# A change to a kernel

A Trainium2 kernel in raw Bass. Each change is traced through the code before it is run; then its result is given, and at the end why.

## The inputs

From the reference program:

~~~python
kernel_name = 'mk_xattn_ffn_d4_seqx_r8_6cdb69'
~~~

The reference program's inputs, by name, type and shape:

~~~text
x: float32 [64, 64, 128]
ctx_2048: float32 [64, 64, 256]
mask_BxS2_fk1: float32 [64, 64]
mask_BxS2_if0: int32 [64, 64]
L0_xattn_W_src: float32 [256, 256]
L0_xattn_b_src: float32 [256]
L0_xattn_W_tgt: float32 [128, 128]
L0_xattn_b_tgt: float32 [128]
L0_xattn_W_out: float32 [128, 256]
L0_xattn_b_out: float32 [128]
L0_ffn_w_router: float32 [128, 8]
L0_ffn_b_router: float32 [8]
L0_ffn_w1: float32 [8, 128, 512]
L0_ffn_b1: float32 [8, 512]
L0_ffn_w2: float32 [8, 512, 128]
L0_ffn_b2: float32 [8, 128]
L1_xattn_Wq: float32 [128, 1024]
L1_xattn_Wkv: float32 [256, 2048]
L1_xattn_null_kv: float32 [2, 64]
L1_xattn_Wout: float32 [1024, 128]
L1_xattn_ln_scale: float32 [128]
L1_xattn_ln_bias: float32 [128]
L1_ffn_Wg: float32 [128, 8]
L1_ffn_W1: float32 [8, 128, 176]
L1_ffn_W2: float32 [8, 128, 176]
L1_ffn_W3: float32 [8, 176, 128]
L1_ffn_Ws1: float32 [128, 352]
L1_ffn_Ws2: float32 [128, 352]
L1_ffn_Ws3: float32 [352, 128]
L2_xattn_W_in: float32 [128, 128]
L2_xattn_b_in: float32 [128]
L2_xattn_g_res: float32 [128]
L2_xattn_g_init: float32 [256]
L2_ffn_router_w: float32 [8, 128]
L2_ffn_router_b: float32 [8]
L2_ffn_gate_w: float32 [8, 128, 256]
L2_ffn_up_w: float32 [8, 128, 256]
L2_ffn_down_w: float32 [8, 256, 128]
L3_xattn_w_qkv: float32 [384, 128]
L3_xattn_w_proj: float32 [128, 128]
L3_xattn_b_proj: float32 [128]
L3_ffn_Wr: float32 [128, 8]
L3_ffn_br: float32 [8]
L3_ffn_W1: float32 [8, 128, 256]
L3_ffn_b1: float32 [8, 256]
L3_ffn_W2: float32 [8, 256, 128]
L3_ffn_b2: float32 [8, 128]
~~~

## The kernel

This version passes the check below. Parts that the changes do not touch are left out, as marked.

~~~python
from contextlib import ExitStack
import concourse.bass as bass
import numpy as np
from concourse import mybir
F32 = mybir.dt.float32
BF16 = mybir.dt.bfloat16
I32 = mybir.dt.int32
ALU = mybir.AluOpType
ACT = mybir.ActivationFunctionType
AX = mybir.AxisListType.X
P = 128
B, S, D, CTX = 64, 64, 128, 256
TILES = B * S // P
GT = 4
GROUPS = TILES // GT
# ... lines 16 to 22 stand in the diff
                 for engine in by_engine for name in by_engine[engine]}
        self.done = named
        self.semaphores = {engine: [named[name] for name in by_engine[engine]] for engine in by_engine}
        self.values = {name: HEADROOM for name in named}
    def at(self):
        return dict(self.values)
    def phase_ends(self, counts, default):
        for name in self.values:
            self.values[name] += counts.get(name, default)
class Link:
    def __init__(self, eng, semaphore, value):
        self.eng, self.semaphore, self.value = eng, semaphore, value
    def __call__(self, instruction):
        self.value = self.value + 1
        instruction.then_inc(self.semaphore, 1)
        self.eng.wait_ge(self.semaphore, self.value)
class Core:
    def __init__(self, nc, ctx):
        self.nc, self.ctx = nc, ctx
        self.x = self.sb("x_tok", [P, TILES, D])
        self.mean_var = self.sb("mean_var", [P, TILES, 2])
        self.rstd = self.sb("rstd", [P, TILES])
        self.ident = self.sb("ident", [P, P])
        self.ctx_loads = 0
    def sb(self, name, shape, dt=F32):
        return self.ctx.enter_context(self.nc.sbuf_tensor(name, shape, dt))
# ... lines 49 to 72 left out
    return isinstance(g, int) and g in which
def experts_phase(core, cfg, io, loaded, out=None):
    nc = core.nc
    n, per = cfg.chunks, cfg.per
    done, at = core.expert_signals.done, core.expert_signals.at()
    with ExitStack() as local:
        def sb(name, shape, dt=F32):
            return local.enter_context(nc.sbuf_tensor(f"{cfg.tag}_{name}", shape, dt))
        def pb(name, shape):
            return local.enter_context(nc.psum_tensor(f"{cfg.tag}_{name}", shape, F32))
        xn = sb("xn", [P, 2, GT, D])
        xt = sb("xt", [P, 2, GN])
# ... lines 85 to 102 left out
        stats = sb("stats", [P, GT, 6])
        mv = sb("mv", [P, GT, 2])
# ... lines 105 to 107 left out
        y_ps = pb("y_ps", [P, GN])
# ... lines 109 to 111 left out
        def _(pe):
            def turn_x(g, buf):
                pe.wait_ge(done["normed"], at["normed"] + g + 1)
                pe.wait_ge(done["x_updated"], at["x_updated"] + g - 2)
                for t in range(GT):
                    mm = nc.tensor.transpose(side[:, t * P:(t + 1) * P], xn[:, buf, t, :], core.ident[:, :])
                mm.then_inc(done["x_turned"], 1)
            def logits(g, buf):
                pe.wait_ge(done["xt_ready"], at["xt_ready"] + g + 1)
# ... lines 121 to 138 left out
            def project(g, buf, c):
                k = g * n + c
                pe.wait_ge(done["activated"], at["activated"] + k - 1)
                nc.tensor.matmul(g_ps[:, c % 2, :], io["w_in"][:, c * P:(c + 1) * P], xt[:, buf, :],
                                 start=True, stop=True).then_inc(done["projected"], 1)
# ... lines 144 to 189 left out
        def _(act_eng):
            def xt_out(g, buf):
                act_eng.wait_ge(done["x_turned"], at["x_turned"] + g + 1)
                nc.scalar.activation(xt[:, buf, :], side[:, :], ACT.Copy).then_inc(done["xt_ready"], 1)
# ... lines 194 to 234 left out
        def _(dve):
# ... lines 236 to 238 left out
            def norm(g, buf):
# ... lines 240 to 320 left out
            def weight(g, c):
# ... lines 322 to 324 left out
                if cfg.gated:
                    dve.wait_ge(done["up_projected"], at["up_projected"] + k + 1)
                    dve.wait_ge(done["weighted"], at["weighted"] + k)
                    V.tensor_tensor(prod[:, :], got, u_ps[:, c % 2, :], ALU.mult).then_inc(done["gated"], 1)
# ... lines 329 to 349 left out
            V.tensor_scalar(std[:, :], core.mean_var[:, :, 1], LN_EPS, None, ALU.add).then_inc(done["std_in"], 1)
# ... lines 351 to 355 left out
            V.reciprocal(core.rstd[:, :], std[:, :]).then_inc(done["rstd"], 1)
            dve.wait_ge(done["rstd"], at["rstd"] + 1)
# ... lines 358 to 375 left out
    counts = {"projected": GROUPS * n, "activated": GROUPS * n, "weighted": GROUPS * n, "summed": GROUPS * n,
              "spread": GROUPS * cfg.spreads, "route_step": GROUPS * cfg.route_steps,
              "update_step": GROUPS * UPDATE_STEPS, "std_in": 1, "std": 1, "rstd": 1, "cleared": 1,
# ... lines 379 to 381 left out
EXPERT_SIGNALS = {
    "PE": ("x_turned", "logits", "w_turned", "y_turned", "projected", "up_projected", "spread", "summed"),
    "ACT": ("xt_ready", "fn_ready", "y_out", "activated", "std"),
    "DVE": ("normed", "routed", "parts_ready", "x_updated", "gated", "weighted", "std_in", "rstd",
# ... lines 386 to 388 left out
HD0 = D // H0
PAIRS0 = H0 // 2
MASKED = -1e30
def over_tiles(eng, body):
    body(0, 0, 0)
    body(1, 1, 0)
    with eng.Fori(1, TILES // 2 - 1) as pair:
        body(pair * 2, 0, pair)
        body(pair * 2 + 1, 1, pair)
    body(TILES - 2, 0, TILES // 2 - 1)
    body(TILES - 1, 1, TILES // 2 - 1)
# ... lines 400 to 405 stand in the diff
    done, at = core.attention_signals.done, core.attention_signals.at()
    ctx_dram = core.dram["ctx_t"]
    k0 = core.ctx_loads
    def body(j, buf, pair):
        sp.wait_ge(done["v_projected"], at["v_projected"] + j - 1)
        src = ctx_dram[:, bass.ds(j, 1), :, :].rearrange("p j h t -> p (j h) t")
        if copies == 1:
            sp.dma_start(bufs[:, buf, :, :], src).then_inc(core.ctx_in[buf], 16)
            return
        src = src.rearrange("p h (b s) -> p (h b) s", b=2)
        for i in range(copies):
            sp.dma_start(bufs[:, buf, :, i, :], src).then_inc(core.ctx_in[buf], 16)
    over_tiles(sp, body)
    core.ctx_loads = k0 + copies * TILES // 2
def new_rstd(core, std, act_eng=None, dve=None):
    nc, done, at = core.nc, core.attention_signals.done, core.attention_signals.at()
# ... lines 422 to 424 left out
    if dve is not None:
        nc.vector.tensor_scalar(std[:, :], core.mean_var[:, :, 1], LN_EPS, None, ALU.add)\
            .then_inc(done["std_in"], 1)
        dve.wait_ge(done["std"], at["std"] + 1)
        nc.vector.reciprocal(core.rstd[:, :], std[:, :]).then_inc(done["rstd"], 1)
        dve.wait_ge(done["rstd"], at["rstd"] + 1)
def add_to_x(core, dve, link, j, result, stats, mv):
    V = core.nc.vector
    xj = core.x[:, bass.ds(j, 1), :]
# ... lines 434 to 438 left out
    V.tensor_copy(core.mean_var[:, bass.ds(j, 1), :], mv[:, :].unsqueeze(1))\
        .then_inc(core.attention_signals.done["updated"], 1)
ADD_STEPS = 3
# ... lines 442 to 450 left out
def l0_attention(core, io, loaded, out=None):
    nc = core.nc
    done, at = core.attention_signals.done, core.attention_signals.at()
    scale = float(HD0) ** -0.5
    with ExitStack() as local:
        def sb(name, shape, dt=F32):
            return local.enter_context(nc.sbuf_tensor("l0a_" + name, shape, dt))
        def pb(name, shape):
            return local.enter_context(nc.psum_tensor("l0a_" + name, shape, F32))
        ctx_sb = sb("ctx", [P, 2, 4, 2, S])
        mask_q = sb("mask_q", [P, B * S])
        mask_k = sb("mask_k", [P, TILES, S])
        xn = sb("xn", [P, 2, D])
        xt = sb("xt", [P, 2, P])
# ... lines 465 to 468 left out
        probs = sb("probs", [P, H0, S])
        top = sb("top", [P, H0])
        pt = sb("pt", [P, PAIRS0, P])
        o_sb = sb("o_sb", [P, H0, HD0])
        inv = sb("inv", [P, H0])
        ot = sb("ot", [P, P])
        ones = sb("ones", [1, P])
        std = sb("std", [P, TILES])
        stats = sb("stats", [P, 6])
        mv = sb("mv", [P, 2])
# ... lines 479 to 483 left out
        o_ps = pb("o_ps", [P, 512])
        ot_ps = pb("ot_ps", [P, 512])
        y_ps = pb("y_ps", [P, 512])
        o_view = o_ps[:, 0:H0 * (HD0 + 1)].rearrange("p (h d) -> p h d", d=HD0 + 1)
        ctx_base = core.ctx_loads
# ... lines 489 to 491 left out
        def _(sp):
            sp.dma_start(mask_q[:, :], core.dram["mask"].rearrange("b s -> (b s)").unsqueeze(0)
                         .broadcast_to([P, B * S])).then_inc(masks_in, 16)
            for b in range(2):
                keys = core.dram["mask"].rearrange("(j b) s -> b j s", b=2)[b:b + 1, :, :]
# ... lines 497 to 500 left out
        def _(pe):
            mmul = nc.tensor.matmul
            def turn_x(j, buf):
                pe.wait_ge(done["normed"], at["normed"] + j + 1)
                pe.wait_ge(done["xt_ready"], at["xt_ready"] + j)
                nc.tensor.transpose(x_ps[:, 0:P], xn[:, buf, :], core.ident[:, :]).then_inc(done["x_turned"], 1)
            def project(j, buf, pair):
                pe.wait_ge(done["xt_ready"], at["xt_ready"] + j + 1)
                pe.wait_ge(done["proj_read"], at["proj_read"] + j)
                pe.wait_ge(core.ctx_in[buf], (pair * 2 + ctx_base + 2) * 16)
# ... lines 511 to 514 left out
                mm.then_inc(done["projected"], 1)
                pe.wait_ge(done["v_ready"], at["v_ready"] + j)
# ... lines 517 to 522 left out
            def scores(j):
                pe.wait_ge(done["proj_read"], at["proj_read"] + j + 1)
                pe.wait_ge(done["s_read"], at["s_read"] + j)
                for b in range(2):
                    mm = mmul(s_ps[b * S:(b + 1) * S, :, :], qt[:, b * S:(b + 1) * S], k_diag[:, b, :, :],
                              start=True, stop=True)
                mm.then_inc(done["scored"], 1)
            def turn_p(j):
                pe.wait_ge(done["exped"], at["exped"] + j + 1)
                pe.wait_ge(done["pt_ready"], at["pt_ready"] + j)
                for c in range(PAIRS0):
                    mm = nc.tensor.transpose(pt_ps[:, c, :], probs[:, 2 * c:2 * c + 2, :], core.ident[:, :])
                mm.then_inc(done["p_turned"], 1)
            def weigh_v(j, buf):
                pe.wait_ge(done["pt_ready"], at["pt_ready"] + j + 1)
                pe.wait_ge(done["v_ready"], at["v_ready"] + j + 1)
                pe.wait_ge(done["o_ready"], at["o_ready"] + j)
# ... lines 540 to 543 left out
                mm.then_inc(done["pv_done"], 1)
            def turn_o(j):
                pe.wait_ge(done["o_ready"], at["o_ready"] + j + 1)
                pe.wait_ge(done["ot_ready"], at["ot_ready"] + j)
                nc.tensor.transpose(ot_ps[:, 0:P], o_sb[:, :, :], core.ident[:, :]).then_inc(done["o_turned"], 1)
            def final(j, buf):
                pe.wait_ge(done["ot_ready"], at["ot_ready"] + j + 1)
                pe.wait_ge(done["updated"], at["updated"] + j)
                mmul(y_ps[:, 0:D], xt[:, buf, :], io["w_o"][:, 0, :], start=True, stop=False)
                mmul(y_ps[:, 0:D], ot[:, :], io["w_o"][:, 1, :], start=False, stop=False)
                mmul(y_ps[:, 0:D], ones[:, :], io["b_o"], start=False, stop=True).then_inc(done["final"], 1)
# ... lines 555 to 575 left out
        def _(act_eng):
            A = nc.scalar
            def xt_out(j, buf):
                act_eng.wait_ge(done["x_turned"], at["x_turned"] + j + 1)
                act_eng.wait_ge(done["final"], at["final"] + j - 1)
                A.activation(xt[:, buf, :], x_ps[:, 0:P], ACT.Copy).then_inc(done["xt_ready"], 1)
            def v_out(j, buf):
                act_eng.wait_ge(done["v_projected"], at["v_projected"] + j + 1)
                act_eng.wait_ge(done["pv_done"], at["pv_done"] + j - 1)
                for b in range(2):
                    for h in range(2):
                        rows = slice(h * S, (h + 1) * S)
                        src = v_ps[rows, b * P:(b + 1) * P].rearrange("p (c h d) -> p c h d", h=2, d=HD0)
                        ins = A.activation(v_diag[rows, buf, b, :, h, 0:HD0], src[:, :, h, :], ACT.Copy)
                ins.then_inc(done["v_ready"], 1)
            def pt_out(j):
                act_eng.wait_ge(done["p_turned"], at["p_turned"] + j + 1)
                act_eng.wait_ge(done["pv_done"], at["pv_done"] + j)
                A.activation(pt[:, :, :], pt_ps[:, :, :], ACT.Copy).then_inc(done["pt_ready"], 1)
            def ot_out(j):
                act_eng.wait_ge(done["o_turned"], at["o_turned"] + j + 1)
                act_eng.wait_ge(done["final"], at["final"] + j)
                A.activation(ot[:, :], ot_ps[:, 0:P], ACT.Identity, bias=io["b_v"]).then_inc(done["ot_ready"], 1)
            def exps(j):
                act_eng.wait_ge(done["shifted"], at["shifted"] + j + 1)
                act_eng.wait_ge(done["p_turned"], at["p_turned"] + j)
                A.activation(probs[:, :, :], s_sb[:, :, :], ACT.Exp, scale=scale).then_inc(done["exped"], 1)
# ... lines 603 to 620 left out
        def _(dve):
            V = nc.vector
            def norm(j, buf):
                dve.wait_ge(done["x_turned"], at["x_turned"] + j - 1)
                V.tensor_scalar(xn[:, buf, :], core.x[:, bass.ds(j, 1), :], core.mean_var[:, bass.ds(j, 1), 0],
                                core.rstd[:, bass.ds(j, 1)], ALU.subtract, ALU.mult).then_inc(done["normed"], 1)
            def qk_out(j):
# ... lines 628 to 632 left out
                for b in range(2):
                    keys = qk_ps[:, P + b * S:P + (b + 1) * S].unsqueeze(1).broadcast_to([P, H0, S])
                    ins = V.scalar_tensor_tensor(k_diag[:, b, :, :], keys, io["b_k"], head, ALU.add, ALU.mult)
                ins.then_inc(done["proj_read"], 1)
            def soften(j):
# ... lines 638 to 646 left out
            def scale_o(j):
# ... lines 648 to 654 left out
            def update(j):
                dve.wait_ge(done["final"], at["final"] + j + 1)
                add_to_x(core, dve, Link(dve, done["add_step"], at["add_step"] + j * ADD_STEPS), j, y_ps[:, 0:D], stats, mv)
# ... lines 658 to 702 left out
HALF = PAIRS1 // 2
# ... lines 704 to 706 left out
def l1_attention(core, io, loaded, out=None):
    nc = core.nc
    done, at = core.attention_signals.done, core.attention_signals.at()
    scale = float(HD1) ** -0.5
    with ExitStack() as local:
        def sb(name, shape, dt=F32):
            return local.enter_context(nc.sbuf_tensor("l1a_" + name, shape, dt))
        ctx_sb = sb("ctx", [P, 2, 2, P])
        xn = sb("xn", [P, 2, D])
        xt = sb("xt", [P, P])
# ... lines 717 to 721 left out
        probs = sb("probs", [P, H1, S])
        top = sb("top", [P, H1])
        null = sb("null", [P, H1])
        pt = sb("pt", [P, PAIRS1, P])
        den = sb("den", [P, H1])
        inv = sb("inv", [P, H1])
        o_sb = sb("o_sb", [P, H1, HD1])
        ot = sb("ot", [P, PAIRS1, P])
        ones = sb("ones", [1, P])
        row = sb("row", [1, D])
        std = sb("std", [P, TILES])
        stats = sb("stats", [P, 6])
        mv = sb("mv", [P, 2])
# ... lines 735 to 741 left out
        act_ps = local.enter_context(nc.psum_tensor("l1a_act_ps", [P, 2, 512], F32))
        dve_ps = local.enter_context(nc.psum_tensor("l1a_dve_ps", [P, 4, 512], F32))
        s_ps = local.enter_context(nc.psum_tensor("l1a_s_ps", [P, 2, 512], F32))
        ctx_base = core.ctx_loads
        v_in = core.v_in
        def number(j, piece):
            if is_tile(j, -1):
                return piece
            return 3 + 7 * j + piece - (3 if is_tile(j, TILES - 1) else 0)
# ... lines 751 to 758 left out
            def body(j, buf, pair):
                sp.wait_ge(done["v_projected"], at["v_projected"] + j - 1)
                sp.sem_inc(core.passed, 1)
                sp.dma_start(ctx_sb[:, buf, :, :], core.dram["ctx_t"][:, bass.ds(j, 1), :, :]
                             .rearrange("p j h t -> p (j h) t")).then_inc(core.ctx_in[buf], 16)
                if is_tile(j, 0):
                    return
                spread(j - 1, 1 - buf)
# ... lines 767 to 780 left out
            def act_bank(j, piece):
                k = number(j, piece)
                pe.wait_ge(done["act_read"], at["act_read"] + (k if piece == XT else k - 1))
                return act_ps[:, piece % 2, :]
            def turn_x(j, buf):
                pe.wait_ge(done["normed"], at["normed"] + j + 2)
                to = act_bank(j, XT)
                nc.tensor.transpose(to[:, 0:P], xn[:, buf, :], core.ident[:, :]).then_inc(done["act_piece"], 1)
# ... lines 789 to 891 left out
            def out_to(j, piece, to, func=ACT.Copy):
                act_eng.wait_ge(done["act_piece"], at["act_piece"] + number(j, piece) + 1)
                src = act_ps[:, piece % 2, 0:P if piece == XT else 512]
                A.activation(to, src, func).then_inc(done["act_read"], 1)
            def exps(j):
                for p in range(2):
                    act_eng.wait_ge(done["shifted"], at["shifted"] + 2 * (j + 1) + p + 1)
                    hs = slice(p * H1 // 2, (p + 1) * H1 // 2)
                    A.activation(probs[:, hs, :], s_sb[:, hs, :], ACT.Exp, scale=scale).then_inc(done["exped"], 1)
                A.activation(null[:, :], top[:, :], ACT.Exp, scale=-scale).then_inc(done["null_ready"], 1)
# ... lines 902 to 925 left out
            def body(j, buf, pair):
                pool.wait_ge(done["y_stats"], at["y_stats"] + j + 1)
                pool.wait_ge(done["updated"], at["updated"] + j)
                G.tensor_tensor(y_var[:, :], y_mv[:, 1:2], eps[:, :], ALU.add).then_inc(done["pool_var"], 1)
                pool.wait_ge(done["pool_var"], at["pool_var"] + j + 1)
                G.tensor_tensor(y_rstd[:, :], y_var[:, :], minus_half[:, :], ALU.pow).then_inc(done["y_rstd"], 1)
            over_tiles(pool, body)
        @block.vector
        def _(dve):
            V = nc.vector
            def norm(j, buf):
                dve.wait_ge(done["projected"], at["projected"] + 2 * (j - 1))
                V.tensor_scalar(xn[:, buf, :], core.x[:, bass.ds(j, 1), :], core.mean_var[:, bass.ds(j, 1), 0],
                                core.rstd[:, bass.ds(j, 1)], ALU.subtract, ALU.mult).then_inc(done["normed"], 1)
# ... lines 940 to 994 left out
            def update(j):
# ... lines 996 to 1051 left out
def l2_depool(core, io, loaded, out=None):
    nc = core.nc
    done, at = core.depool_signals.done, core.depool_signals.at()
    with ExitStack() as local:
        def sb(name, shape, dt=F32):
            return local.enter_context(nc.sbuf_tensor("l2d_" + name, shape, dt))
        def pb(name, shape):
            return local.enter_context(nc.psum_tensor("l2d_" + name, shape, F32))
# ... lines 1060 to 1062 left out
        last = sb("last", [B, S])
# ... lines 1064 to 1071 left out
        xn = sb("xn", [P, 2, GT, D])
        xt = sb("xt", [P, GN])
        ctx_sb = sb("ctx", [P, 2, GT, CTX])
# ... lines 1075 to 1081 left out
        stats = sb("stats", [P, GT, 6])
        mv = sb("mv", [P, GT, 2])
        m_ps = pb("m_ps", [P, 2, 512])
        x_ps = pb("x_ps", [P, GN])
        y_ps = pb("y_ps", [P, 2, GN])
# ... lines 1087 to 1090 left out
        def _(sp):
            sp.dma_start(lens[:, :], core.dram["lens"]).then_inc(core.lens_in, 16)
            start_later_loads(core, sp, 4)
            tokens = core.dram["ctx_tok"].rearrange("(t p) f -> p t f", p=P)
            def body(g, buf):
                sp.wait_ge(done["patches"], at["patches"] + g - 1)
                sp.sem_inc(core.passed, 1)
                sp.dma_start(ctx_sb[:, buf, :, :], tokens[:, bass.ds(g * GT, GT), :]).then_inc(core.ctx_in[buf], 16)
            in_pairs(sp, body)
        @block.tensor
        def _(pe):
            mmul = nc.tensor.matmul
            def turn_x(g, buf):
                pe.wait_ge(done["normed"], at["normed"] + g + 1)
                pe.wait_ge(done["xt_ready"], at["xt_ready"] + g)
                for t in range(GT):
                    mm = nc.tensor.transpose(x_ps[:, t * P:(t + 1) * P], xn[:, buf, t, :], core.ident[:, :])
                mm.then_inc(done["x_turned"], 1)
            def mix(g, buf):
# ... lines 1110 to 1112 left out
                for t in range(GT):
                    to = y_ps[:, buf, t * P:(t + 1) * P]
# ... lines 1115 to 1124 left out
            def body(g, buf):
                if not is_group(g, GROUPS - 1):
                    turn_x(g + 1, 1 - buf)
                mix(g, buf)
                if not is_group(g, 0):
                    turn_y(g - 1)
# ... lines 1131 to 1148 left out
        def _(act_eng):
            A = nc.scalar
# ... lines 1151 to 1154 left out
            def group(g, buf, pair):
                y_out(g, buf)
                if not is_group(g, GROUPS - 1):
                    act_eng.wait_ge(done["x_turned"], at["x_turned"] + g + 2)
                    A.activation(xt[:, :], x_ps[:, :], ACT.Copy).then_inc(done["xt_ready"], 1)
                if not is_group(g, GROUPS - 2, GROUPS - 1):
                    squares_of(g + 2, buf, pair + 1)
            def squares_of(g, buf, pair):
                act_eng.wait_ge(core.ctx_in[buf], (pair + base + 1) * 16)
# ... lines 1164 to 1169 left out
            A.activation(std[:, :], std[:, :], ACT.Sqrt).then_inc(done["std"], 1)
            act_eng.wait_ge(done["std_in"], at["std_in"] + 2)
            A.activation(ms[:, :], ms[:, :], ACT.Sqrt).then_inc(done["std"], 1)
# ... lines 1173 to 1176 left out
            act_eng.wait_ge(done["x_turned"], at["x_turned"] + 1)
            A.activation(xt[:, :], x_ps[:, :], ACT.Copy).then_inc(done["xt_ready"], 1)
# ... lines 1179 to 1186 left out
        def _(pool):
            G = nc.gpsimd
            G.memset(minus_half[:, :], -0.5).then_inc(done["pool_setup"], 1)
            pool.wait_ge(done["pool_setup"], at["pool_setup"] + 1)
            def body(g, buf):
                pool.wait_ge(done["msq"], at["msq"] + g + 1)
                pool.wait_ge(done["patches"], at["patches"] + g)
                G.tensor_tensor(scale_c[:, :], msq[:, :], minus_half[:, :], ALU.pow).then_inc(done["scale_c"], 1)
            in_pairs(pool, body)
        @block.vector
        def _(dve):
            V = nc.vector
            def norm(g, buf):
                dve.wait_ge(done["x_turned"], at["x_turned"] + g - 1)
# ... lines 1201 to 1205 left out
                ins.then_inc(done["normed"], 1)
# ... lines 1207 to 1218 left out
            def update(g):
# ... lines 1220 to 1231 left out
                V.tensor_copy(core.mean_var[:, bass.ds(g * GT, GT), :], mv[:, :, :]).then_inc(done["updated"], 1)
# ... lines 1233 to 1274 left out
            for n in range(8):
                dve.wait_ge(done["spread"], at["spread"] + n + 1)
                V.tensor_scalar(flat[:, n * 512:(n + 1) * 512], m_ps[0:S, n % 2, :], io["number"], None, ALU.is_equal)\
# ... lines 1278 to 1288 left out
            update(GROUPS - 1)
    core.ctx_loads += GROUPS // 2
    if out is not None:
        store_x(core, out)
DEPOOL_SIGNALS = {
    "PE": ("x_turned", "mixed", "y_turned", "spread", "m_made"),
    "ACT": ("xt_ready", "y_out", "square_step", "std"),
    "Pool": ("pool_setup", "scale_c"),
    "DVE": ("normed", "patches", "msq", "updated", "update_step", "std_in", "setup_step", "plugged", "compared",
            "m_out"),
}
H3 = 16
HD3 = D // H3
KEYS3 = 2 * S
BANK_HEADS = 512 // KEYS3
BANKS3 = H3 // BANK_HEADS
def l3_attention(core, io, loaded, out=None):
# ... lines 1306 to 1322 stand in the diff
        s_sb = sb("s_sb", [P, H3, KEYS3])
        probs = sb("probs", [P, H3, KEYS3])
        top = sb("top", [P, H3])
        pt = sb("pt", [P, H3, P])
        inv = sb("inv", [P, H3])
        o_sb = sb("o_sb", [P, H3, HD3])
        ot = sb("ot", [P, P])
        ones = sb("ones", [1, P])
        std = sb("std", [P, TILES])
        stats = sb("stats", [P, 6])
        mv = sb("mv", [P, 2])
        act_ps = pb("act_ps", [P, 2, 512])
        s_ps = pb("s_ps", [P, BANKS3, BANK_HEADS, KEYS3])
# ... lines 1336 to 1542 stand in the diff
L1_FFN = Experts("l1f", 14, 1, ACT.Silu, top=2, gated=True)
L1_FFN.shared = True
L2_FFN = Experts("l2f", 16, 2, ACT.Silu, top=2, gated=True, br=True)
L3_FFN = Experts("l3f", 16, 2, ACT.Relu, top=1, b1=True, b2=True, br=True, times_prob=True)
WEIGHT_SLOTS = {1: "a", 5: "a", 3: "b", 7: "b"}
LOADED_IN = {5: 2, 7: 4}
SLOT_WORDS = {"a": 2 * L0_FFN.chunks * P, "b": 3 * L1_FFN.chunks * P}
PART_ROWS = (0, 32, 64)
SHARED_ROW = 96
def opening(core, src, loads):
    nc = core.nc
    kinds = (core.expert_signals, core.attention_signals, core.depool_signals)
    with ExitStack() as local:
        stats = local.enter_context(nc.sbuf_tensor("open_stats", [P, GT, 6], F32))
        mv = local.enter_context(nc.sbuf_tensor("open_mv", [P, GT, 2], F32))
        block = local.enter_context(nc.Block())
        @block.sync
        def _(sp):
            for g in range(GROUPS):
                sp.dma_start(core.x[:, g * GT:(g + 1) * GT, :],
                             src[g * GN:(g + 1) * GN, :].rearrange("(t p) d -> p t d", p=P))\
# ... lines 1564 to 1567 left out
        def _(pe):
            for kind in kinds:
                for semaphore in kind.semaphores.get("PE", ()):
                    pe.sem_inc(semaphore, HEADROOM)
        @block.scalar
        def _(act_eng):
            for kind in kinds:
                for semaphore in kind.semaphores.get("ACT", ()):
                    act_eng.sem_inc(semaphore, HEADROOM)
        @block.gpsimd
        def _(pool):
            for kind in kinds:
                for semaphore in kind.semaphores.get("Pool", ()):
                    pool.sem_inc(semaphore, HEADROOM)
        @block.vector
        def _(dve):
            V = nc.vector
            for kind in kinds:
                for semaphore in kind.semaphores.get("DVE", ()):
                    dve.sem_inc(semaphore, HEADROOM)
            link = Link(dve, core.statistics_step, 0)
            for g in range(GROUPS):
                dve.wait_ge(core.x_in[g], 16)
                for t in range(GT):
                    ins = V.bn_stats(stats[:, t, :], core.x[:, g * GT + t, :])
                link(ins)
                for t in range(GT):
                    ins = V.bn_aggr(mv[:, t, :], stats[:, t, :])
                link(ins)
                link(V.tensor_copy(core.mean_var[:, g * GT:(g + 1) * GT, :], mv[:, :, :]))
def program(nc, dram, out, phases="01234567"):
    with ExitStack() as ctx:
        core = Core(nc, ctx)
        core.expert_signals = Signals(nc, ctx, "experts", EXPERT_SIGNALS)
        core.attention_signals = Signals(nc, ctx, "attention", ATTENTION_SIGNALS)
        core.depool_signals = Signals(nc, ctx, "depool", DEPOOL_SIGNALS)
# ... lines 1604 to 1609 stand in the diff
        core.x_in = [ctx.enter_context(nc.semaphore(f"x_in_{g}")) for g in range(GROUPS)]
        core.passed = ctx.enter_context(nc.semaphore("passed"))
        core.out_done = ctx.enter_context(nc.semaphore("out_done"))
        loads, io = [], {}
        slots = {name: core.sb(f"weight_slot_{name}", [P, size]) for name, size in SLOT_WORDS.items()}
        later = {after: [] for after in LOADED_IN.values()}
        core.later = later
        def load(phase, *names):
            taken = [0]
            if str(phase) not in phases:
                return
            sem = ctx.enter_context(nc.semaphore(f"loaded_{phase}"))
            for name in names:
                a = dram[name]
                part = name.split("_", 1)[1]
                if phase in WEIGHT_SLOTS and part in ("w_in", "w_up", "w_out"):
# ... lines 1626 to 1628 left out
                    if part == "w_out":
# ... lines 1630 to 1636 left out
        sem0 = ctx.enter_context(nc.semaphore("loaded_consts"))
# ... lines 1638 to 1663 left out
        last = phases[-1]
        for p in sorted(int(c) for c in phases):
            got, held = ready[p]
            to = out if str(p) == last else None
# ... lines 1668 to 1671 left out
def laid_out(inputs):
# ... lines 1673 to 1680 left out
    ctx = a["ctx_2048"].reshape(TILES, P, 2, P)
# ... lines 1682 to 1717 left out
    step = np.arange(S)[:, None] - np.arange(S)[None, :]
# ... lines 1719 to 1770 left out
def kernel(**inputs):
# ... lines 1772 to 1777 left out
    dram = {n: nc.dram_tensor("in_" + n, a.shape, _mybir.dt.from_np(a.dtype), kind="ExternalInput").ap()
# ... lines 1779 to 1783 left out
~~~

## The check

Each version is built for the chip and then run in the instruction-level simulator with its race detector on. The run must end, and the outputs must be finite and agree with the reference within bounds. A version can fail by a data race, a semaphore race, a deadlock, NaN or inf, wrong values, a read of memory that it has not written, or a refusal by the build. The simulator fills memory that was never written with NaN and refuses most reads of bytes that still belong to an earlier tile. The race detector takes semaphore waits and drains, with what follows from them, as order. Queue order serves between TensorE's matmuls and transposes, except in the row-tile case below; on another engine it does not order a compute instruction's write after an earlier compute instruction's read, whatever the distance. It also counts as data races, when nothing orders them, two engines on one PSUM bank and 32-partition quadrant, reads included; two matmuls from different row tiles of one tiling mode into one bank and quadrant; and two Pool instructions in which different Q7 cores both read or both write the same 16 partitions, the cores being counted from each operand's start partition. A wait on an engine's compute instruction covers its earlier compute instructions. Most reads of SBUF or PSUM bytes last written under another tensor's name are refused, padding included.

## Change 1, to the kernel above

~~~diff
--- before.py
+++ after.py
@@ -16,7 +16,8 @@
 GN = GT * P
 NE = 8
 LN_EPS = 1e-5
-HEADROOM = 8
+SLOTS = 4
+HEADROOM = 16
 class Signals:
     def __init__(self, nc, ctx, kind, by_engine):
         named = {name: ctx.enter_context(nc.semaphore(f"{kind}_{name}"))
@@ -400,6 +401,16 @@
 def start_later_loads(core, sp, phase):
     for dst, dram, sem in core.later[phase]:
         sp.dma_start(dst, dram).then_inc(sem, 16)
+def over_slots(eng, step):
+    for slot in range(SLOTS):
+        step(slot, slot, 0)
+    with eng.Fori(1, TILES // SLOTS - 1) as quad:
+        for slot in range(SLOTS):
+            step(quad * SLOTS + slot, slot, quad)
+    for slot in range(SLOTS):
+        step(TILES - SLOTS + slot, slot, TILES // SLOTS - 1)
+def up_to_last(j):
+    return min(j, TILES - 1) if isinstance(j, int) else j
 def is_tile(j, *which):
     return isinstance(j, int) and j in which
 def load_contexts(core, sp, bufs, copies=1):
@@ -1306,17 +1317,15 @@
     nc = core.nc
     done, at = core.attention_signals.done, core.attention_signals.at()
     scale = float(HD3) ** -0.5
-    X, P0, O = 0, 1, 1 + BANKS3
-    PIECES = 2 + BANKS3
     with ExitStack() as local:
         def sb(name, shape, dt=F32):
             return local.enter_context(nc.sbuf_tensor("l3a_" + name, shape, dt))
         def pb(name, shape):
             return local.enter_context(nc.psum_tensor("l3a_" + name, shape, F32))
-        k_all = sb("k_all", [P, 2, 2, 2, S])
-        ctx_v = sb("ctx_v", [S, 2, 2, D])
-        v_all = sb("v_all", [P, 2, 2, H3, HD3 + 1])
-        xn = sb("xn", [P, 2, D])
+        k_all = sb("k_all", [P, SLOTS, 2, 2, S])
+        ctx_v = sb("ctx_v", [S, SLOTS, 2, D])
+        v_all = sb("v_all", [P, SLOTS, 2, H3, HD3 + 1])
+        xn = sb("xn", [P, SLOTS, D])
         xt = sb("xt", [P, P])
         qt = sb("qt", [P, P])
         q_head = sb("q_head", [P, 2, H3, S])
@@ -1336,207 +1345,233 @@
         qkv_ps = pb("qkv_ps", [P, 4, P])
         o_ps = pb("o_ps", [P, 512])
         o_view = o_ps[:, 0:H3 * (HD3 + 1)].rearrange("p (h d) -> p h d", d=HD3 + 1)
-        ctx_base = core.ctx_loads
-        def number(j, piece):
-            if is_tile(j, -1):
-                return 0
-            return 1 + PIECES * j + piece - (1 if is_tile(j, TILES - 1) else 0)
+        y_ps = qkv_ps[:, 0, :]
+        loads_before = core.slot_loads
         def heads_of(p):
             return slice(p * BANK_HEADS, (p + 1) * BANK_HEADS)
+        def context_loads(quad):
+            return (2 * quad + loads_before + 2) * 16
         block = local.enter_context(nc.Block())
         @block.sync
         def _(sp):
             tokens = core.dram["ctx_tok"].rearrange("(j b s) f -> s j b f", b=2, s=S)
-            def body(j, buf, pair):
-                sp.wait_ge(done["pv_done"], at["pv_done"] + j - 1)
+            def step(j, slot, quad):
+                sp.wait_ge(done["pv_done"], at["pv_done"] + j - 3)
                 sp.sem_inc(core.passed, 1)
                 keys = core.dram["ctx_t"][:, bass.ds(j, 1), 0, :].rearrange("p j (b s) -> p (j b) s", b=2)
-                sp.dma_start(k_all[:, buf, :, 0, :], keys).then_inc(core.ctx_in[buf], 16)
-                sp.dma_start(ctx_v[:, buf, :, :], tokens[:, bass.ds(j, 1), :, D:2 * D]
-                             .rearrange("s j b f -> s (j b) f")).then_inc(core.ctx_in[buf], 16)
-            over_tiles(sp, body)
+                sp.dma_start(k_all[:, slot, :, 0, :], keys).then_inc(core.slot_in[slot], 16)
+                sp.dma_start(ctx_v[:, slot, :, :], tokens[:, bass.ds(j, 1), :, D:2 * D]
+                             .rearrange("s j b f -> s (j b) f")).then_inc(core.slot_in[slot], 16)
+            over_slots(sp, step)
         @block.tensor
         def _(pe):
             mmul = nc.tensor.matmul
-            def act_bank(j, piece):
-                k = number(j, piece)
-                same = piece == P0 and is_tile(j, TILES - 1)
-                pe.wait_ge(done["act_read"], at["act_read"] + (k if same else k - 1))
-                return act_ps[:, (piece + 1) % 2, :]
-            def turn_x(j, buf):
-                pe.wait_ge(done["normed"], at["normed"] + j + 2)
-                to = act_bank(j, X)
-                nc.tensor.transpose(to[:, 0:P], xn[:, buf, :], core.ident[:, :]).then_inc(done["act_piece"], 1)
-            def project(j):
-                pe.wait_ge(done["act_read"], at["act_read"] + number(j, X) + 1)
-                pe.wait_ge(done["k_ready"], at["k_ready"] + j + 1)
-                for i in range(2):
-                    mmul(qkv_ps[:, i, :], io["w_qkv"][:, i * D:(i + 1) * D], xt[:, :], start=True, stop=True)
+            def project(i):
+                pe.wait_ge(done["xt_ready"], at["xt_ready"] + i + 1)
+                pe.wait_ge(done["k_ready"], at["k_ready"] + i)
+                pe.wait_ge(done["updated"], at["updated"] + i - 3)
+                for part in range(2):
+                    mmul(qkv_ps[:, part, :], io["w_qkv"][:, part * D:(part + 1) * D], xt[:, :], start=True, stop=True)
                 for b in range(2):
                     mm = mmul(qkv_ps[S:P, 2 + b, :], xt[:, b * S:(b + 1) * S], io["w_qkv"][:, 2 * D:3 * D],
                               start=True, stop=True)
                 mm.then_inc(done["projected"], 1)
-            def scores(j, buf, pair):
-                pe.wait_ge(done["q_ready"], at["q_ready"] + j + 2)
-                pe.wait_ge(core.ctx_in[buf], (2 * pair + ctx_base + 2) * 16)
-                pe.wait_ge(done["shifted"], at["shifted"] + BANKS3 * (j + 1))
+            def turn_x(i, slot):
+                pe.wait_ge(done["normed"], at["normed"] + i + 1)
+                pe.wait_ge(done["xt_ready"], at["xt_ready"] + i)
+                if not is_tile(i, 0, 1, 2):
+                    pe.wait_ge(done["pt_ready"], at["pt_ready"] + BANKS3 * (i - 3))
+                nc.tensor.transpose(act_ps[:, 1, 0:P], xn[:, slot, :], core.ident[:, :])\
+                    .then_inc(done["x_turned"], 1)
+            def scores(i, slot, quad):
+                pe.wait_ge(done["q_ready"], at["q_ready"] + i + 1)
+                pe.wait_ge(core.slot_in[slot], context_loads(quad))
                 for p in range(BANKS3):
+                    pe.wait_ge(done["shifted"], at["shifted"] + BANKS3 * (i - 1) + p + 1)
                     for h in range(BANK_HEADS):
                         for b in range(2):
                             mm = mmul(s_ps[b * S:(b + 1) * S, p, h, :], q_head[:, b, p * BANK_HEADS + h, :],
-                                      k_all[:, buf, b, :, :], start=True, stop=True)
+                                      k_all[:, slot, b, :, :], start=True, stop=True)
                     mm.then_inc(done["scored"], 1)
             def turn_p(j):
                 for p in range(BANKS3):
                     pe.wait_ge(done["exped"], at["exped"] + BANKS3 * j + p + 1)
-                    to = act_bank(j, P0 + p)
+                    if p == 0:
+                        pe.wait_ge(done["ot_ready"], at["ot_ready"] + j)
+                    elif p == 1:
+                        pe.wait_ge(done["xt_ready"], at["xt_ready"] + up_to_last(j + 3) + 1)
+                    else:
+                        pe.wait_ge(done["pt_ready"], at["pt_ready"] + BANKS3 * j + p - 1)
                     for h in range(BANK_HEADS):
-                        mm = nc.tensor.transpose(to[:, h * P:(h + 1) * P], probs[:, p * BANK_HEADS + h, :],
-                                                 core.ident[:, :])
-                    mm.then_inc(done["act_piece"], 1)
-            def weigh_v(j, buf):
+                        mm = nc.tensor.transpose(act_ps[:, p % 2, h * P:(h + 1) * P],
+                                                 probs[:, p * BANK_HEADS + h, :], core.ident[:, :])
+                    mm.then_inc(done["p_turned"], 1)
+            def turn_o(i):
+                pe.wait_ge(done["o_ready"], at["o_ready"] + i + 1)
+                pe.wait_ge(done["pt_ready"], at["pt_ready"] + BANKS3 * i + BANKS3 - 1)
+                nc.tensor.transpose(act_ps[:, 0, 0:P], o_sb[:, :, :], core.ident[:, :]).then_inc(done["o_turned"], 1)
+            def weigh_v(j, slot):
                 pe.wait_ge(done["v_ready"], at["v_ready"] + j + 1)
-                pe.wait_ge(done["k_ready"], at["k_ready"] + j + 1)
-                pe.wait_ge(done["updated"], at["updated"] + j)
+                pe.wait_ge(done["o_ready"], at["o_ready"] + j)
                 for p in range(BANKS3):
-                    pe.wait_ge(done["act_read"], at["act_read"] + number(j, P0 + p) + 1)
+                    pe.wait_ge(done["pt_ready"], at["pt_ready"] + BANKS3 * j + p + 1)
                     for h in range(p * BANK_HEADS, (p + 1) * BANK_HEADS):
                         for b in range(2):
                             mm = mmul(o_ps[b * S:(b + 1) * S, h * (HD3 + 1):(h + 1) * (HD3 + 1)],
-                                      pt[:, h, b * S:(b + 1) * S], v_all[:, buf, b, h, :], start=True, stop=True)
+                                      pt[:, h, b * S:(b + 1) * S], v_all[:, slot, b, h, :], start=True, stop=True)
                 mm.then_inc(done["pv_done"], 1)
-            def turn_o(j):
-                pe.wait_ge(done["o_ready"], at["o_ready"] + j + 1)
-                to = act_bank(j, O)
-                nc.tensor.transpose(to[:, 0:P], o_sb[:, :, :], core.ident[:, :]).then_inc(done["act_piece"], 1)
-            def final(j):
-                pe.wait_ge(done["act_read"], at["act_read"] + number(j, O) + 1)
-                mmul(o_ps[:, 0:D], ot[:, :], io["w_proj"], start=True, stop=False)
-                mmul(o_ps[:, 0:D], ones[:, :], io["b_proj"], start=False, stop=True).then_inc(done["final"], 1)
-            def body(j, buf, pair):
-                last = is_tile(j, TILES - 1)
-                if not last:
-                    turn_x(j, 1 - buf)
+            def final(i):
+                pe.wait_ge(done["ot_ready"], at["ot_ready"] + i + 1)
+                pe.wait_ge(done["k_ready"], at["k_ready"] + up_to_last(i + 3) + 1)
+                mmul(y_ps, ot[:, :], io["w_proj"], start=True, stop=False)
+                mmul(y_ps, ones[:, :], io["b_proj"], start=False, stop=True).then_inc(done["final"], 1)
+            def step(j, slot, quad):
+                if not is_tile(j, TILES - 2, TILES - 1):
+                    project(j + 2)
+                if not is_tile(j, TILES - 3, TILES - 2, TILES - 1):
+                    turn_x(j + 3, (slot + 3) % SLOTS)
+                if not is_tile(j, TILES - 1):
+                    scores(j + 1, (slot + 1) % SLOTS, quad + (slot + 1) // SLOTS)
+                if not is_tile(j, 0):
+                    turn_o(j - 1)
+                turn_p(j)
                 if not is_tile(j, 0):
                     final(j - 1)
-                if not last:
-                    project(j)
-                turn_p(j)
-                weigh_v(j, buf)
-                if not last:
-                    scores(j, 1 - buf, pair + buf)
-                turn_o(j)
+                weigh_v(j, slot)
             for s, v in loaded:
                 pe.wait_ge(s, v)
             pe.wait_ge(done["cleared"], at["cleared"] + 1)
-            turn_x(-1, 0)
-            project(-1)
-            scores(-1, 0, 0)
-            over_tiles(pe, body)
+            turn_x(0, 0)
+            project(0)
+            turn_x(1, 1)
+            project(1)
+            turn_x(2, 2)
+            scores(0, 0, 0)
+            over_slots(pe, step)
+            turn_o(TILES - 1)
             final(TILES - 1)
         @block.scalar
         def _(act_eng):
             A = nc.scalar
-            def out_to(j, piece, to):
-                act_eng.wait_ge(done["act_piece"], at["act_piece"] + number(j, piece) + 1)
-                src = act_ps[:, (piece + 1) % 2, 0:P if piece in (X, O) else 512]
-                A.activation(to, src, ACT.Copy).then_inc(done["act_read"], 1)
-            def exps(j):
+            def xt_out(i):
+                act_eng.wait_ge(done["x_turned"], at["x_turned"] + i + 1)
+                act_eng.wait_ge(done["projected"], at["projected"] + i)
+                A.activation(xt[:, :], act_ps[:, 1, 0:P], ACT.Copy).then_inc(done["xt_ready"], 1)
+            def pt_out(j):
+                act_eng.wait_ge(done["pv_done"], at["pv_done"] + j)
                 for p in range(BANKS3):
-                    act_eng.wait_ge(done["shifted"], at["shifted"] + BANKS3 * (j + 1) + p + 1)
+                    act_eng.wait_ge(done["p_turned"], at["p_turned"] + BANKS3 * j + p + 1)
+                    A.activation(pt[:, heads_of(p), :], act_ps[:, p % 2, :], ACT.Copy).then_inc(done["pt_ready"], 1)
+            def ot_out(i):
+                act_eng.wait_ge(done["o_turned"], at["o_turned"] + i + 1)
+                act_eng.wait_ge(done["final"], at["final"] + i)
+                A.activation(ot[:, :], act_ps[:, 0, 0:P], ACT.Copy).then_inc(done["ot_ready"], 1)
+            def exps(i):
+                for p in range(BANKS3):
+                    act_eng.wait_ge(done["shifted"], at["shifted"] + BANKS3 * i + p + 1)
+                    act_eng.wait_ge(done["p_turned"], at["p_turned"] + BANKS3 * (i - 1) + p + 1)
                     A.activation(probs[:, heads_of(p), :], s_sb[:, heads_of(p), :], ACT.Exp, scale=scale)\
                         .then_inc(done["exped"], 1)
-            def body(j, buf, pair):
-                last = is_tile(j, TILES - 1)
-                if not last:
-                    out_to(j, X, xt[:, :])
-                for p in range(BANKS3):
-                    out_to(j, P0 + p, pt[:, heads_of(p), :])
-                out_to(j, O, ot[:, :])
-                if not last:
-                    exps(j)
+            def step(j, slot, quad):
+                if not is_tile(j, TILES - 3, TILES - 2, TILES - 1):
+                    xt_out(j + 3)
+                if not is_tile(j, 0):
+                    ot_out(j - 1)
+                pt_out(j)
+                if not is_tile(j, TILES - 1):
+                    exps(j + 1)
             new_rstd(core, std, act_eng=act_eng)
-            out_to(-1, X, xt[:, :])
-            exps(-1)
-            over_tiles(act_eng, body)
+            for i in range(3):
+                xt_out(i)
+            exps(0)
+            over_slots(act_eng, step)
+            ot_out(TILES - 1)
         @block.gpsimd
         def _(pool):
             G = nc.gpsimd
-            def body(j, buf, pair):
-                pool.wait_ge(core.ctx_in[buf], (2 * pair + ctx_base + 2) * 16)
+            def q_and_v(i, slot, quad):
+                pool.wait_ge(done["pv_done"], at["pv_done"] + i - 3)
+                pool.wait_ge(core.slot_in[slot], context_loads(quad))
                 pool.sem_inc(core.passed, 1)
-                G.tensor_copy(v_all[0:S, buf, :, :, 0:HD3],
-                              ctx_v[:, buf, :, :].rearrange("p b (h d) -> p b h d", d=HD3)).then_inc(done["v_ready"], 1)
-                pool.wait_ge(done["k_ready"], at["k_ready"] + j + 1)
-                pool.wait_ge(done["scored"], at["scored"] + BANKS3 * j)
+                G.tensor_copy(v_all[0:S, slot, :, :, 0:HD3],
+                              ctx_v[:, slot, :, :].rearrange("p b (h d) -> p b h d", d=HD3))\
+                    .then_inc(done["v_ready"], 1)
+                pool.wait_ge(done["k_ready"], at["k_ready"] + i + 1)
+                pool.wait_ge(done["scored"], at["scored"] + BANKS3 * i)
                 for b in range(2):
                     ins = G.tensor_tensor(q_head[:, b, :, :],
                                           qt[:, b * S:(b + 1) * S].unsqueeze(1).broadcast_to([P, H3, S]),
                                           io["heads"].unsqueeze(2).broadcast_to([P, H3, S]), ALU.mult)
                 ins.then_inc(done["q_ready"], 1)
+            def step(j, slot, quad):
+                if not is_tile(j, TILES - 2, TILES - 1):
+                    q_and_v(j + 2, (slot + 2) % SLOTS, quad + (slot + 2) // SLOTS)
             for s, v in loaded:
                 pool.wait_ge(s, v)
             pool.wait_ge(done["cleared"], at["cleared"] + 2)
-            over_tiles(pool, body)
+            q_and_v(0, 0, 0)
+            q_and_v(1, 1, 0)
+            over_slots(pool, step)
         @block.vector
         def _(dve):
             V = nc.vector
-            def norm(j, buf):
-                dve.wait_ge(done["projected"], at["projected"] + j - 1)
-                V.tensor_scalar(xn[:, buf, :], core.x[:, bass.ds(j, 1), :], core.mean_var[:, bass.ds(j, 1), 0],
-                                core.rstd[:, bass.ds(j, 1)], ALU.subtract, ALU.mult).then_inc(done["normed"], 1)
-            def qkv_out(j, buf):
-                dve.wait_ge(done["projected"], at["projected"] + j + 1)
-                dve.wait_ge(done["q_ready"], at["q_ready"] + j)
-                dve.wait_ge(done["pv_done"], at["pv_done"] + j - 1)
+            def norm(i, slot):
+                dve.wait_ge(done["x_turned"], at["x_turned"] + i - 3)
+                V.tensor_scalar(xn[:, slot, :], core.x[:, bass.ds(i, 1), :], core.mean_var[:, bass.ds(i, 1), 0],
+                                core.rstd[:, bass.ds(i, 1)], ALU.subtract, ALU.mult).then_inc(done["normed"], 1)
+            def qkv_out(i, slot):
+                dve.wait_ge(done["projected"], at["projected"] + i + 1)
+                dve.wait_ge(done["q_ready"], at["q_ready"] + i)
+                dve.wait_ge(done["pv_done"], at["pv_done"] + i - 3)
                 V.tensor_copy(qt[:, :], qkv_ps[:, 0, :])
-                V.tensor_copy(k_all[:, buf, :, 1, :], qkv_ps[:, 1, :].rearrange("p (b s) -> p b s", b=2))
-                V.tensor_copy(v_all[S:P, buf, :, :, 0:HD3],
+                V.tensor_copy(k_all[:, slot, :, 1, :], qkv_ps[:, 1, :].rearrange("p (b s) -> p b s", b=2))
+                V.tensor_copy(v_all[S:P, slot, :, :, 0:HD3],
                               qkv_ps[S:P, 2:4, :].rearrange("p b (h d) -> p b h d", d=HD3))\
                     .then_inc(done["k_ready"], 1)
-            def soften(j):
-                link = Link(dve, done["soft_step"], at["soft_step"] + BANKS3 * j)
-                dve.wait_ge(done["exped"], at["exped"] + BANKS3 * j)
+            def soften(i):
+                link = Link(dve, done["soft_step"], at["soft_step"] + BANKS3 * i)
                 for p in range(BANKS3):
-                    dve.wait_ge(done["scored"], at["scored"] + BANKS3 * j + p + 1)
+                    dve.wait_ge(done["scored"], at["scored"] + BANKS3 * i + p + 1)
+                    dve.wait_ge(done["exped"], at["exped"] + BANKS3 * (i - 1) + p + 1)
                     link(V.tensor_reduce(top[:, heads_of(p)], s_ps[:, p, :, :], AX, ALU.max))
                     V.tensor_tensor(s_sb[:, heads_of(p), :], s_ps[:, p, :, :],
                                     top[:, heads_of(p)].unsqueeze(2).broadcast_to([P, BANK_HEADS, KEYS3]),
                                     ALU.subtract).then_inc(done["shifted"], 1)
             def scale_o(j):
                 dve.wait_ge(done["pv_done"], at["pv_done"] + j + 1)
+                dve.wait_ge(done["o_turned"], at["o_turned"] + j)
                 link = Link(dve, done["o_step"], at["o_step"] + j)
                 link(V.reciprocal(inv[:, :], o_view[:, :, HD3]))
                 V.tensor_tensor(o_sb[:, :, :], o_view[:, :, 0:HD3],
                                 inv[:, :].unsqueeze(2).broadcast_to([P, H3, HD3]), ALU.mult)\
                     .then_inc(done["o_ready"], 1)
-            def update(j):
-                dve.wait_ge(done["final"], at["final"] + j + 1)
-                add_to_x(core, dve, Link(dve, done["add_step"], at["add_step"] + j * ADD_STEPS), j, o_ps[:, 0:D], stats, mv)
-            def body(j, buf, pair):
-                last = is_tile(j, TILES - 1)
+            def update(i):
+                dve.wait_ge(done["final"], at["final"] + i + 1)
+                add_to_x(core, dve, Link(dve, done["add_step"], at["add_step"] + i * ADD_STEPS), i, y_ps, stats, mv)
+            def step(j, slot, quad):
+                if not is_tile(j, TILES - 2, TILES - 1):
+                    qkv_out(j + 2, (slot + 2) % SLOTS)
+                if not is_tile(j, TILES - 1):
+                    soften(j + 1)
+                if not is_tile(j, TILES - 4, TILES - 3, TILES - 2, TILES - 1):
+                    norm(j + 4, slot)
                 if not is_tile(j, 0):
                     update(j - 1)
-                if not last:
-                    qkv_out(j + 1, 1 - buf)
                 scale_o(j)
-                if not last:
-                    soften(j + 1)
-                if not is_tile(j, TILES - 2, TILES - 1):
-                    norm(j + 2, buf)
             V.memset(ones[:, :], 1.0).then_inc(done["cleared"], 1)
             V.memset(v_all[:, :, :, :, :], 1.0).then_inc(done["cleared"], 1)
             dve.wait_ge(done["cleared"], at["cleared"] + 2)
             new_rstd(core, std, dve=dve)
             for s, v in loaded:
                 dve.wait_ge(s, v)
-            norm(0, 0)
-            norm(1, 1)
+            for i in range(SLOTS):
+                norm(i, i)
             qkv_out(0, 0)
+            qkv_out(1, 1)
             soften(0)
-            over_tiles(dve, body)
+            over_slots(dve, step)
             update(TILES - 1)
-    core.ctx_loads += TILES
+    core.slot_loads += 2 * TILES // SLOTS
     if out is not None:
         store_x(core, out)
 L0_FFN = Experts("l0f", 32, 4, ACT.Gelu, top=1, b1=True, b2=True, br=True)
@@ -1604,6 +1639,8 @@
         core.statistics_step = ctx.enter_context(nc.semaphore("statistics_step"))
         core.dram = dram
         core.ctx_in = [ctx.enter_context(nc.semaphore(f"ctx_in_{b}")) for b in range(2)]
+        core.slot_in = [ctx.enter_context(nc.semaphore(f"slot_in_{slot}")) for slot in range(SLOTS)]
+        core.slot_loads = 0
         core.v_in = [ctx.enter_context(nc.semaphore(f"v_in_{b}")) for b in range(2)]
         core.lens_in = ctx.enter_context(nc.semaphore("lens_in"))
         core.masks_in = ctx.enter_context(nc.semaphore("masks_in"))
~~~

### Trace

1. Hunks in order.
   - `HEADROOM` goes from 8 to 16, and `SLOTS = 4` is added.
   - `over_slots` and `up_to_last` are added.
   - l3: `k_all`, `ctx_v`, `v_all` and `xn` go from 2 to 4 slots.
   - l3: `y_ps = qkv_ps[:, 0, :]` takes over from `o_ps[:, 0:D]`.
   - l3: SP, PE, ACT, Pool and DVE get new orders. `act_piece`/`act_read` become `x_turned`, `xt_ready`, `p_turned`, `pt_ready`, `o_turned` and `ot_ready`.
   - program: `slot_in[4]` and `slot_loads` are added.

2. Loop indices. TILES is 32, so the order is steps 0..3, then quad 1..6 (j 4..27), then 28..31 with quad 7. At j=27 `norm(j + 4)` touches tile 31. At j=28 `turn_x(31)`, `project(30)` and `scores(29)` run. At j=29 `project(31)` runs. Each tile is handled once, and `(slot + k) % SLOTS` equals the tile number mod 4.

3. Could a `slot_in` wait be met by the wrong increments? Tile 4q+s needs `(2q+2)*16`, and two DMAs per tile give exactly that. The next load of the slot waits for `pv_done` at j-3, so tile j-4 is weighed. `weigh_v` waited for `v_ready` from Pool, after Pool's own `slot_in` wait, and PE made its wait in `scores`. Both waiters have passed, and so have the readers of `ctx_v` and `k_all`.

4. Signals. BANKS3 is 4, and the lowest new offset is -3, above -16. The six names are already used in l0 with the same engines. Their `at` in l3 depends on phase counts in left-out lines. The old l3 already waits on `k_ready` and `q_ready`, which the printed l0 lines never increment, so those counts appear to separate used signals from unused ones. The lines for the six names are not printed.

5. `act_ps` bank 1 holds `turn_x` and turn_p p=1,3. `turn_x(j+3)` waits `pt_ready` 4j, so all of tile j-1 is read, and `xt_ready` j+3. turn_p(j) p=1 waits `xt_ready` j+4, so xt_out(j+3) has read. p=3 waits `pt_ready` 4j+2, which covers p=1. At j=29..31 there is no turn_x and `up_to_last` gives 32. Is tile j-1's p=3 still being read? `weigh_v(j-1)` waited `pt_ready` 4j on PE, so no.

6. Bank 0 holds p=0,2 and turn_o. p=0 waits `ot_ready` j, p=2 waits `pt_ready` 4j+1, and turn_o(j-1) waits `pt_ready` 4(j-1)+3. Each earlier reader is covered.

7. The `qkv_ps` bank is now shared by project, final, qkv_out and update.
   - `project(j+2)` follows final(j-2) and waits `updated` j-1, which is update(j-2) done. It also waits `k_ready` j+2, so qkv_out(j+1) is done.
   - `final(j-1)` waits `k_ready` j+3, so qkv_out(j+2) has read the bank.
   - At the tail, final(29) follows no project(32). Is update(28) done? turn_o(29) waits `o_ready` 30; scale_o(29) follows update(28) on DVE, and a wait covers earlier instructions. The same holds for final(30) and final(31).
   - Accumulation: the Trainium skill's PSUM page says a start clears the written-bits of the whole bank on the quadrants written. The two matmuls of final are adjacent on PE with no start between them, and the qkv groups are single matmuls. No sum is lost.

8. Removed waits in `weigh_v`: `k_ready` and `updated`. The v_all half written by DVE: `scores(j)` waited `q_ready` j+1, and Pool waited `k_ready` j+1 before it. At j=0 that is scores(0) in the prologue. `o_ps` no longer holds y, so `o_ready` j alone frees it. The `mv` reuse in update(i): final(i) comes after project(i+3), which waited `updated` i; for i≥29 the `o_ready` route of step 7 serves.

9. Write after read on the buffers that DVE writes.
   - `top`: scored(i,p) follows PE's wait on `shifted` 4(i-1)+p+1.
   - `s_sb`: waits `exped` of tile i-1.
   - `inv`: pv_done(j) follows `o_ready` j.
   - `o_sb`: waits `o_turned` j.
   - `qt`: waits `q_ready` i.
   - `xn`: norm(i) waits `x_turned` i-3, so turn_x(i-4) has read.

   Read after write for `top` and `inv` goes through `link`, as the skill's VectorE page requires.

10. Other buffers. `xt_out(i)` waits `projected` i. `pt_out` waits `pv_done` j. `ot_out` waits `final` i. `exps(i)` waits `p_turned` of tile i-1, piece by piece. `q_head` waits `scored` 4i. The s_ps banks wait `shifted` one by one. Pool's v_all rows 0:S wait `pv_done` i-3, and the all-ones memset comes before, through `cleared` +2.

11. Deadlock, from the start. PE does turn_x(0), project(0), turn_x(1), then project(1) on `k_ready` 1, which qkv_out(0) gives. turn_x(2) needs xt_out(1), free after project(0). scores(0) needs q_and_v(0). qkv_out(1) needs `q_ready` 1. Step 0: project(2) needs xt_out(2) and qkv_out(1), both available; scores(1) needs q_and_v(1) (`scored` 4) and soften(0). turn_p(0) p=1 needs xt_out(3), after project(2), which PE has issued. Step 1: turn_o(0) needs scale_o(0) after pv_done(0). final(0) needs qkv_out(3), which DVE runs before update(0) and after scale_o(0); its `q_ready` 3 comes from q_and_v(2), needing `scored` 8 from scores(1). No cycle.

12. Middle and end. At j=10, project(12) needs `updated` 9, from DVE step 9. turn_x(13) needs norm(13) of DVE step 9. final(9) needs qkv_out(12), at the head of DVE step 10. SP's load 12 needs pv_done of tile 8. At j=31, final(30) needs `k_ready` 32. After the loop, turn_o(31), ot_out(31), final(31) and update(31) follow each other. This also closes.

13. Space and legality. PSUM stays at 2+4+1+1 = 8 banks. SBUF grows by about 7.3 KiB per partition inside l3 only: 2048+2048+2304+1024 bytes. The full total cannot be formed. Pool touches no PSUM, each DVE instruction has at most one PSUM input, and `ones` is written before final through `cleared`. Four semaphores are added; the total cannot be formed.

14. Weighing. No printed line leaves an access unordered or a wait without its increment. The riskiest new access is final writing y into the qkv bank, closed by `done["k_ready"]` at `up_to_last(i + 3) + 1` together with project's `updated` wait at i-3 and the `o_ready` order at the tail. What remains uncertain is the left-out phase counts for the newly used signals. The forecast is a pass.

Verdict before the run: it passes the check (chance of passing: 86 in 100).

### Result

The version passed the check.

## Why change 1 passed

A near version failed with a data race:

~~~text
PsumBankConflict: PSUM bank conflict (core 0): DVE READ(l3a_o_ps) and the earlier PE WRITE(l3a_o_ps) both use PSUM bank 7, partitions 0-31, and nothing orders them: the earlier instruction is PE instruction #5815 and engine DVE is only synchronized with PE instructions through #5814.
Prior Instruction I-14095 :  PE Matmult wait:S[attention_updated]>=80 out=[dt.float32@l3a_o_ps_set+256:[[512, 128], [1, 128]]] in=[dt.float32@s_l3a_w_proj_set:[[128, 128], [1, 128]], dt.float32@l3a_ot_set:[[128, 128], [1, 128]]] start_tensor_calc=True stop_tensor_calc=False tile_size=(128, 128) tile_position=(0, 0) 
[cut]
~~~

From that version to this one (the hunks that bear on the fault; 3 others are left out):

~~~diff
--- before.py
+++ after.py
@@ -1346,5 +1346,5 @@
         o_ps = pb("o_ps", [P, 512])
         o_view = o_ps[:, 0:H3 * (HD3 + 1)].rearrange("p (h d) -> p h d", d=HD3 + 1)
-        y_ps = o_ps[:, 256:256 + D]
+        y_ps = qkv_ps[:, 0, :]
         loads_before = core.slot_loads
         def heads_of(p):
@@ -1370,4 +1370,5 @@
                 pe.wait_ge(done["xt_ready"], at["xt_ready"] + i + 1)
                 pe.wait_ge(done["k_ready"], at["k_ready"] + i)
+                pe.wait_ge(done["updated"], at["updated"] + i - 3)
                 for part in range(2):
                     mmul(qkv_ps[:, part, :], io["w_qkv"][:, part * D:(part + 1) * D], xt[:, :], start=True, stop=True)
@@ -1423,5 +1423,5 @@
             def final(i):
                 pe.wait_ge(done["ot_ready"], at["ot_ready"] + i + 1)
-                pe.wait_ge(done["updated"], at["updated"] + i)
+                pe.wait_ge(done["k_ready"], at["k_ready"] + up_to_last(i + 3) + 1)
                 mmul(y_ps, ot[:, :], io["w_proj"], start=True, stop=False)
                 mmul(y_ps, ones[:, :], io["b_proj"], start=False, stop=True).then_inc(done["final"], 1)
@@ -1433,10 +1433,10 @@
                 if not is_tile(j, TILES - 1):
                     scores(j + 1, (slot + 1) % SLOTS, quad + (slot + 1) // SLOTS)
+                if not is_tile(j, 0):
+                    turn_o(j - 1)
                 turn_p(j)
                 if not is_tile(j, 0):
-                    turn_o(j - 1)
+                    final(j - 1)
                 weigh_v(j, slot)
-                if not is_tile(j, 0):
-                    final(j - 1)
             for s, v in loaded:
                 pe.wait_ge(s, v)
@@ -1556,7 +1556,7 @@
                 if not is_tile(j, TILES - 4, TILES - 3, TILES - 2, TILES - 1):
                     norm(j + 4, slot)
-                scale_o(j)
                 if not is_tile(j, 0):
                     update(j - 1)
+                scale_o(j)
             V.memset(ones[:, :], 1.0).then_inc(done["cleared"], 1)
             V.memset(v_all[:, :, :, :, :], 1.0).then_inc(done["cleared"], 1)
~~~

The riskiest choice is where `final` writes y, because PE and DVE may not use one PSUM bank and quadrant unordered. That rule is in the check and on the Trainium skill's PSUM page.

The near version kept y in `o_ps[:, 256:256 + D]` and issued `final(j - 1)` right after `weigh_v(j, slot)`. `final` waited on `updated`, as the message's PE write does. DVE ran `scale_o(j)` before `update(j - 1)`. `scale_o` reads `o_view` after `pv_done` at j+1 and, as printed, `o_turned` at j. `turn_o(j - 1)` is issued before `weigh_v(j, slot)`, so the two waits cover PE only through the last `weigh_v` matmul, likely #5814. The next matmul, #5815 with `start_tensor_calc=True`, writes `l3a_o_ps` at +256. The DVE read is the reciprocal or multiply of `scale_o`, since `update`, the other reader of `o_ps`, waits on `final`. Disjoint columns do not help.

The passing version sets `y_ps = qkv_ps[:, 0, :]`, so nothing but `weigh_v` writes `o_ps`, and that write is held by `o_ready`. In the qkv bank, `final(i)` waits `k_ready` at `up_to_last(i + 3) + 1`, so `qkv_out(i + 3)` has read. `project(i)` waits `updated` at `i - 3`, so older y is consumed. At the tail, `turn_o` waits `o_ready`, and DVE runs `update(j - 1)` before `scale_o(j)`.

On a chip. No chip run of this version is shown, and a pass in the simulator leaves that open.

The trace in hindsight. The forecast was right. Step 7 decided it: it recounts `k_ready` j+3 for `final(j-1)`, `updated` j-1 for `project(j+2)`, and the tail through `o_ready`. Step 8 adds that `o_ps` no longer holds y, which is the near version's fault removed. Step 4 rested on left-out phase counts and step 13 on totals of space and semaphores that are not printed; the pass settles these for the check. The trace did not single out the DVE order of `update` before `scale_o` as a choice, though its tail argument uses it.

To carry over. When a matmul result moves to another PSUM bank or its issue moves past another group, list every other engine's accesses to the whole bank and quadrant, reads and writes, and find for each what orders it against the new write (waits and drains, with what follows from them), in the loop's tail too.
